# A small GpSimd multiply placed between the semaphore wait and the indirect DMAs in token dispatch and expert write-back

A Trainium2 kernel in raw Bass, reviewed for correctness before it was run.

## The reference

~~~python
import numpy as np
import jax
import jax.numpy as jnp
def _softmax(x, axis=-1):
    return jax.nn.softmax(x, axis=axis)
def _gelu(x):
    return jax.nn.gelu(x, approximate=True)
def _silu(x):
    return jax.nn.silu(x)
def _sigmoid(x):
    return jax.nn.sigmoid(x)
def _layernorm(x, axis=-1, eps=1e-05):
    m = jnp.mean(x, axis=axis, keepdims=True)
    v = jnp.var(x, axis=axis, keepdims=True)
    return (x - m) / jnp.sqrt(v + eps)
def _scatter_add(tgt, idx, src, axis=0):
    return tgt.at[idx].add(src)
def _segment_sum(src, seg, n):
    return jax.ops.segment_sum(src, seg, n)
kernel_name = 'mk_sandwich_d1_jaxref_r8_e79bdc'
def setup_inputs(seed: int=0):
    np.random.seed(seed)
    _w = jnp.asarray
    def _L0_attn_setup():
        import jax, jax.numpy as jnp
        import numpy as np
        import math
        EMBED_DIM = 256
        HEAD_NUM = 2
        B, S = (2, 512)
        key = jax.random.key(seed)
        ks = jax.random.split(key, 9)
        bf16 = jnp.bfloat16
        d = EMBED_DIM
        scale = 1.0 / math.sqrt(d)
        base = jax.random.normal(ks[0], (B, S, d), dtype=bf16)
        def lin(k):
            kw, kb = jax.random.split(k)
            W = jax.random.uniform(kw, (d, d), dtype=jnp.float32, minval=-scale, maxval=scale).astype(bf16)
            b = jax.random.uniform(kb, (d,), dtype=jnp.float32, minval=-scale, maxval=scale).astype(bf16)
            return (W, b)
        Wq, bq = lin(ks[1])
        Wk, bk = lin(ks[2])
        Wv, bv = lin(ks[3])
        Wo, bo = lin(ks[4])
        return {'base': base, 'Wq': Wq, 'bq': bq, 'Wk': Wk, 'bk': bk, 'Wv': Wv, 'bv': bv, 'Wo': Wo, 'bo': bo}
    _L0_attn_in = _L0_attn_setup()
    def _L0_ffn_setup():
        import jax, jax.numpy as jnp
        import numpy as np
        B, S, H, F, E, K = (2, 128, 256, 688, 8, 2)
        key = jax.random.key(seed)
        k0, k1, k2, k3, k4 = jax.random.split(key, 5)
        x = jax.random.normal(k0, (B, S, H), dtype=jnp.float32)
        router_w = jax.random.normal(k1, (E, H), dtype=jnp.float32) * 0.02
        gate_w = jax.random.normal(k2, (E, F, H), dtype=jnp.float32) * 0.02
        up_w = jax.random.normal(k3, (E, F, H), dtype=jnp.float32) * 0.02
        down_w = jax.random.normal(k4, (E, H, F), dtype=jnp.float32) * 0.02
        return {'x': x, 'router_w': router_w, 'gate_w': gate_w, 'up_w': up_w, 'down_w': down_w}
    _L0_ffn_in = _L0_ffn_setup()
    _d = {'L0_attn_base': _L0_attn_in['base'], 'L0_attn_Wq': _L0_attn_in['Wq'], 'L0_attn_bq': _L0_attn_in['bq'], 'L0_attn_Wk': _L0_attn_in['Wk'], 'L0_attn_bk': _L0_attn_in['bk'], 'L0_attn_Wv': _L0_attn_in['Wv'], 'L0_attn_bv': _L0_attn_in['bv'], 'L0_attn_Wo': _L0_attn_in['Wo'], 'L0_attn_bo': _L0_attn_in['bo'], 'L0_ffn_router_w': _L0_ffn_in['router_w'], 'L0_ffn_gate_w': _L0_ffn_in['gate_w'], 'L0_ffn_up_w': _L0_ffn_in['up_w'], 'L0_ffn_down_w': _L0_ffn_in['down_w']}
    _x0 = _d['L0_attn_base']
    _d['L0_attn_base'] = jax.random.normal(jax.random.fold_in(jax.random.key(seed), 1), (16, 256, 256), dtype=_x0.dtype)
    del _x0
    return _d
def reference(L0_attn_base, L0_attn_Wq, L0_attn_bq, L0_attn_Wk, L0_attn_bk, L0_attn_Wv, L0_attn_bv, L0_attn_Wo, L0_attn_bo, L0_ffn_router_w, L0_ffn_gate_w, L0_ffn_up_w, L0_ffn_down_w):
    def _L0_attn_ref(base, Wq, bq, Wk, bk, Wv, bv, Wo, bo):
        import jax, jax.numpy as jnp
        import numpy as np
        import math
        EMBED_DIM = 256
        HEAD_NUM = 2
        B, S = (2, 512)
        H = HEAD_NUM
        b, s, d = base.shape
        hd = d // H
        relu = jax.nn.relu
        q = relu(base @ Wq.T + bq)
        k = relu(base @ Wk.T + bk)
        v = relu(base @ Wv.T + bv)
        def split_heads(x):
            return x.reshape(b, s, H, hd).transpose(0, 2, 1, 3)
        q, k, v = (split_heads(q), split_heads(k), split_heads(v))
        scale = 1.0 / math.sqrt(hd)
        scores = jnp.einsum('bhqd,bhkd->bhqk', q, k) * jnp.asarray(scale, q.dtype)
        attn = jax.nn.softmax(scores, axis=-1)
        y = jnp.einsum('bhqk,bhkd->bhqd', attn, v)
        y = y.transpose(0, 2, 1, 3).reshape(b, s, d)
        y = relu(y @ Wo.T + bo)
        return y.astype(base.dtype)
    def _L0_ffn_ref(x, router_w, gate_w, up_w, down_w):
        import jax, jax.numpy as jnp
        import numpy as np
        B, S, H, F, E, K = (2, 128, 256, 688, 8, 2)
        b, s, h = x.shape
        xf = x.reshape(-1, h)
        logits = xf @ router_w.T
        top_v, top_i = jax.lax.top_k(logits, K)
        probs = jax.nn.softmax(top_v.astype(jnp.float32), axis=-1).astype(logits.dtype)
        combine = jnp.sum(jax.nn.one_hot(top_i, E, dtype=x.dtype) * probs[..., None], axis=1)
        g = jnp.einsum('th,efh->etf', xf, gate_w)
        u = jnp.einsum('th,efh->etf', xf, up_w)
        y = jnp.einsum('etf,ehf->eth', jax.nn.silu(g) * u, down_w)
        out = jnp.einsum('te,eth->th', combine, y)
        return out.reshape(b, s, h)
    x = L0_attn_base
    x = x + _layernorm(_L0_attn_ref(_layernorm(x, axis=-1), L0_attn_Wq, L0_attn_bq, L0_attn_Wk, L0_attn_bk, L0_attn_Wv, L0_attn_bv, L0_attn_Wo, L0_attn_bo), axis=-1)
    x = x + _layernorm(_L0_ffn_ref(_layernorm(x, axis=-1), L0_ffn_router_w, L0_ffn_gate_w, L0_ffn_up_w, L0_ffn_down_w), axis=-1)
    return x
_drawn_inputs = setup_inputs
def setup_inputs(seed=0):
    import zlib
    import numpy as np
    out = dict(_drawn_inputs(seed))
    spreads = {}
    factors = {}
    for name, (base, spread) in spreads.items():
        noise = np.random.default_rng([zlib.crc32(name.encode()), seed]).standard_normal(out[name].shape)
        drawn = base * np.exp(spread * noise) if base else spread * noise
        out[name] = jnp.asarray(drawn.astype(out[name].dtype))
    for name, factor in factors.items():
        out[name] = (out[name] * factor).astype(out[name].dtype)
    return out
~~~

## The kernel before

This version passed the check below.

Parts that the change does not touch are left out, as marked.

~~~python
import concourse.bass as bass
from concourse import mybir
from contextlib import ExitStack
BATCHES, SEQ, DIM, HEADS = 16, 256, 256, 2
HEAD_DIM = DIM // HEADS
EXPERTS, FFN, TOP_K = 8, 688, 2
P = 128
TOKENS = BATCHES * SEQ
ROW_TILES = SEQ // P
CHUNKS = DIM // P
SLOTS = TOKENS * TOP_K
MOE_TILES = (SLOTS + EXPERTS * (P - 1)) // P
REGION = TOKENS + P
DUMMY_ROW = EXPERTS * REGION
ROW_WORDS = DIM // 2 + 2
NOWHERE = 1 << 20
HALF = FFN // 2
PIECES = (128, 128, HALF - 256)
PARTS = 3
EPS = 1e-5
TAIL_ROWS = 4
TAIL_GROUPS = TOKENS // (P * TAIL_ROWS)
def build(nc, base, wqT, wkT, wvT, woT, bq, bk, bv, bo, routerT, gate_up, down, out):
    fp32, bf16, i32 = mybir.dt.float32, mybir.dt.bfloat16, mybir.dt.int32
    ALU, ACT, AX = mybir.AluOpType, mybir.ActivationFunctionType, mybir.AxisListType
    dispatched = nc.dram_tensor("dispatched", [DUMMY_ROW + P, ROW_WORDS], i32, kind="Internal").ap()
    expert_out = nc.dram_tensor("expert_out", [SLOTS, DIM], fp32, kind="Internal").ap()
    residual = nc.dram_tensor("residual", [TOKENS, DIM], bf16, kind="Internal").ap()
    ctx = ExitStack()
    with ctx:
        def sb(name, shape, dt):
            return ctx.enter_context(nc.sbuf_tensor(name, shape, dt))
        def pb(name):
            return ctx.enter_context(nc.psum_tensor(name, [P, 512], fp32))
        def sem(name):
            return ctx.enter_context(nc.semaphore(name))
        gu_w = sb("gu_w", [P, EXPERTS * CHUNKS * PARTS, 2 * FFN], bf16)
        down_w = sb("down_w", [P, EXPERTS, 6 * DIM], fp32)
        stage = sb("stage", [P, 2 * FFN], fp32)
        payload = sb("payload", [P, 8, ROW_WORDS], i32)
        attn_w = sb("attn_w", [P, 4, CHUNKS, DIM], bf16)
        qk_bias = sb("qk_bias", [P, 2, HEADS], bf16)
        qk_biasf = sb("qk_biasf", [P, 2, HEADS], fp32)
        row_bias = sb("row_bias", [P, 2, DIM], bf16)
        router32 = sb("router32", [P, CHUNKS, EXPERTS], fp32)
        router_w = sb("router_w", [P, PARTS, CHUNKS, EXPERTS], bf16)
        identf = sb("identf", [P, P], fp32)
        ident = sb("ident", [P, P], bf16)
        before = sb("before", [P, P], bf16)
        ones = sb("ones", [P, P], bf16)
        y_buf = sb("y_buf", [P, 3, DIM], fp32)
        xT_buf = sb("xT_buf", [P, 3, CHUNKS, P], bf16)
        meta = sb("meta", [P, 3, 2], i32)
        hT = sb("hT", [P, 2, 3, P], fp32)
        ln_stats = sb("ln_stats", [P, 3, ROW_TILES, 6], fp32)
        ln_mv = sb("ln_mv", [P, 3, ROW_TILES, 2], bf16)
        ln_var = sb("ln_var", [P, 3, ROW_TILES], bf16)
        ln_std = sb("ln_std", [P, 3, ROW_TILES], bf16)
        ln_inv = sb("ln_inv", [P, 3, ROW_TILES], fp32)
        ln_sum = sb("ln_sum", [P, 3, ROW_TILES], fp32)
        ln_mean = sb("ln_mean", [P, 3, ROW_TILES], bf16)
        half = sb("half", [P, ROW_TILES], bf16)
        minus_half = sb("minus_half", [P, TAIL_ROWS], fp32)
        tail_var = sb("tail_var", [P, 2, TAIL_ROWS], fp32)
        sm_max = sb("sm_max", [P, 4], fp32)
        sm_total = sb("sm_total", [P, 4], fp32)
        sm_sum = sb("sm_sum", [P, 4], bf16)
        sm_inv = sb("sm_inv", [P, 4], fp32)
        logits = sb("logits", [P, ROW_TILES, EXPERTS], fp32)
        above = sb("above", [P, ROW_TILES, EXPERTS, EXPERTS], fp32)
        level = sb("level", [P, ROW_TILES, EXPERTS, EXPERTS], fp32)
        lower = sb("lower", [P, EXPERTS, EXPERTS], fp32)
        rank = sb("rank", [P, ROW_TILES, EXPERTS], fp32)
        chosen = sb("chosen", [P, ROW_TILES, TOP_K, EXPERTS], fp32)
        picked = sb("picked", [P, ROW_TILES, TOP_K, EXPERTS], fp32)
        picked2 = sb("picked2", [P, ROW_TILES, TOP_K, EXPERTS], fp32)
        top = sb("top", [P, ROW_TILES, TOP_K], fp32)
        gap = sb("gap", [P, ROW_TILES], fp32)
        gap_exp = sb("gap_exp", [P, ROW_TILES], fp32)
        denom = sb("denom", [P, ROW_TILES], fp32)
        prob = sb("prob", [P, ROW_TILES, TOP_K], fp32)
        mask = sb("mask", [P, ROW_TILES, EXPERTS], bf16)
        count = sb("count", [P, 2, EXPERTS], bf16)
        place = sb("place", [P, ROW_TILES, EXPERTS], fp32)
        region_start = sb("region_start", [P, EXPERTS], fp32)
        slotf = sb("slotf", [P, ROW_TILES, TOP_K], fp32)
        slot = sb("slot", [P, 2, ROW_TILES * TOP_K], i32)
        dest = sb("dest", [P, ROW_TILES, TOP_K], i32)
        pad_place = sb("pad_place", [P, EXPERTS], fp32)
        pad_slot = sb("pad_slot", [P, EXPERTS], i32)
        pad_row = sb("pad_row", [P, ROW_WORDS], i32)
        total = sb("total", [P, EXPERTS], fp32)
        tile_first = sb("tile_first", [1, 32], fp32)
        tiles_of = sb("tiles_of", [1, EXPERTS], fp32)
        tiles_upto = sb("tiles_upto", [1, EXPERTS], fp32)
        tile_no = sb("tile_no", [1, MOE_TILES], fp32)
        tile_expert = sb("tile_expert", [1, MOE_TILES], fp32)
        tile_skipped = sb("tile_skipped", [1, MOE_TILES], fp32)
        tile_local = sb("tile_local", [1, MOE_TILES], fp32)
        tile_rowf = sb("tile_rowf", [1, MOE_TILES], fp32)
        table = sb("table", [1, 2, MOE_TILES], i32)
        tail_stats = sb("tail_stats", [P, 2, TAIL_ROWS, 6], fp32)
        tail_mv = sb("tail_mv", [P, 2, TAIL_ROWS, 2], fp32)
        tail_inv = sb("tail_inv", [P, 2, TAIL_ROWS], fp32)
        tail_shift = sb("tail_shift", [P, 2, TAIL_ROWS], fp32)
        work = down_w[:, EXPERTS // 2:, :].rearrange("p e n -> p (e n)").bitcast(bf16)
        used = [0]
        def carve(n):
            used[0] += n
            return work[:, used[0] - n:used[0]]
        def carve2(n):
            return carve(2 * n).rearrange("p (b n) -> p b n", b=2)
        W = ROW_TILES * DIM
        x_in, x_again, x1 = carve2(W), carve2(W), carve2(W)
        q_sb, k_sb, v_sb = carve2(W), carve2(W), carve2(W)
        xn, xnT, oo, yT, xfT = carve(W), carve(W), carve(W), carve(W), carve(W)
        probs, probsT = carve(4 * SEQ), carve(4 * SEQ)
        def rows(ap):
            return ap.rearrange("p (t d) -> p t d", t=ROW_TILES)
        gated = stage[:, 0:FFN].rearrange("p (a n) -> p a n", a=2)
        hidden = stage[:, FFN:2 * FFN].rearrange("p (a n) -> p a n", a=2)
        reached = stage[0:1, 0:MOE_TILES * EXPERTS].rearrange("p (j e) -> p j e", e=EXPERTS)
        passed = stage[0:1, MOE_TILES * EXPERTS:2 * MOE_TILES * EXPERTS].rearrange("p (j e) -> p j e", e=EXPERTS)
        filled = stage[0:1, 0:EXPERTS * 32].rearrange("p (e i) -> p e i", i=32)
        TW = TAIL_ROWS * DIM
        over = gu_w[:, :, :].rearrange("p a n -> p (a n)")
        tail_y = over[:, 0:TAIL_GROUPS * 2 * TW * 2].bitcast(fp32).rearrange(
            "p (g k r d) -> p g k r d", g=TAIL_GROUPS, k=TOP_K, d=DIM)
        tail_x = over[:, TAIL_GROUPS * 4 * TW:TAIL_GROUPS * 5 * TW].rearrange(
            "p (g r d) -> p g r d", g=TAIL_GROUPS, d=DIM)
        tail_xs = over[:, TAIL_GROUPS * 5 * TW:TAIL_GROUPS * 5 * TW + 4 * TW].bitcast(fp32).rearrange(
            "p (g r d) -> p g r d", g=2, d=DIM)
        bank = [pb(f"bank{n}") for n in range(8)]
        ps_xT = bank[0][:, :].bitcast(bf16)[:, 0:512].rearrange("p (c t) -> p c t", c=CHUNKS)
        ps_xfT = bank[0][:, :].bitcast(bf16)[:, 512:1024].rearrange("p (c t) -> p c t", c=CHUNKS)
        ps_q, ps_k = bank[1][:, :], bank[2][:, :]
        ps_s = [bank[3][:, :], bank[4][:, :]]
        ps_pT = bank[5][:, :].bitcast(bf16)
        ps_y = bank[6][:, :]
        ps_o = bank[7][:, :]
        ps_logits = bank[7][:, 0:ROW_TILES * EXPERTS]
        ps_place = bank[7][:, 64:64 + ROW_TILES * EXPERTS]
        ps_total = bank[7][:, 128:128 + EXPERTS]
        ps_gate, ps_up = [bank[0], bank[2]], [bank[1], bank[3]]
        ps_hT, ps_out, ps_x = [bank[4], bank[5]], bank[6], bank[7]
        s_const = sem("s_const")
        s_ident = sem("s_ident")
        s_attn_w = sem("s_attn_w")
        s_small = sem("s_small")
        s_prep = sem("s_prep")
        s_router = sem("s_router")
        s_x = [sem(f"s_x_in{n}") for n in range(2)]
        s_xa = [sem(f"s_x_again{n}") for n in range(2)]
        s_xn = sem("s_xn")
        s_xT_ps = sem("s_xT_ps")
        s_xT = sem("s_xT")
        s_var = [sem(f"s_var{n}") for n in range(3)]
        s_root = [sem(f"s_root{n}") for n in range(3)]
        s_tvar, s_troot = sem("s_tvar"), sem("s_troot")
        s_q_ps, s_k_ps, s_v_ps = sem("s_q_ps"), sem("s_k_ps"), sem("s_v_ps")
        s_q_raw, s_k_raw, s_v_raw = sem("s_q_raw"), sem("s_k_raw"), sem("s_v_raw")
        s_q, s_k, s_v = sem("s_q"), sem("s_k"), sem("s_v")
        s_v_sum = sem("s_v_sum")
        s_s_ps, s_s = sem("s_s_ps"), sem("s_s")
        s_sub, s_exp, s_p = sem("s_sub"), sem("s_exp"), sem("s_p")
        s_pT_ps, s_pT = sem("s_pT_ps"), sem("s_pT")
        s_y_ps, s_y = sem("s_y_ps"), sem("s_y")
        s_o_ps, s_o = sem("s_o_ps"), sem("s_o")
        s_x1, s_x1_saved = sem("s_x1"), [sem(f"s_x1_saved{n}") for n in range(2)]
        s_xf, s_xfT_ps, s_xfT = sem("s_xf"), sem("s_xfT_ps"), sem("s_xfT")
        s_lg_ps, s_mask = sem("s_lg_ps"), sem("s_mask")
        s_gap, s_gexp = sem("s_gap"), sem("s_gexp")
        s_place_ps, s_slot = sem("s_place_ps"), sem("s_slot")
        s_sent = [sem(f"s_sent{n}") for n in range(2)]
        s_stage, s_hi, s_r1, s_mid, s_lo = sem("s_stage"), sem("s_hi"), sem("s_r1"), sem("s_mid"), sem("s_lo")
        s_down = sem("s_down")
        c_ln1, c_sm, c_out, c_rt = sem("c_ln1"), sem("c_sm"), sem("c_out"), sem("c_rt")
        s_total_ps, s_pad, s_pad_sent, s_table = sem("s_total_ps"), sem("s_pad"), sem("s_pad_sent"), sem("s_table")
# ... lines 179 to 218 left out
                    tile(3 * r + 1 + n, (1 + n) % 3)
            tile(MOE_TILES - 1, (MOE_TILES - 1) % 3)
        assert (MOE_TILES - 2) % 3 == 0
        block = ctx.enter_context(nc.Block())
        @block.sync
        def _(sp):
            base_rows = base.rearrange("b (t p) d -> b p t d", p=P)
            for n, w in enumerate((wqT, wkT, wvT, woT)):
                sp.dma_start(attn_w[:, n, :, :], w.rearrange("(c p) n -> p c n", p=P)).then_inc(s_attn_w, 16)
            def load_x(b, buf):
                if not (isinstance(b, int) and b < 2):
                    wait(sp, s_xn, b - 1)
                sp.dma_start(rows(x_in[:, buf, :]), base_rows[b]).then_inc(s_x[buf], 16)
            load_x(0, 0)
            sp.dma_start(qk_bias[:, 0, :], bq.rearrange("(h p) -> p h", p=P),
                         allow_slow_non_contiguous=True).then_inc(s_small, 16)
            sp.dma_start(qk_bias[:, 1, :], bk.rearrange("(h p) -> p h", p=P),
                         allow_slow_non_contiguous=True).then_inc(s_small, 16)
            sp.dma_start(row_bias[:, 0, :], bv.rearrange("(a d) -> a d", a=1).to_broadcast([P, DIM])
                         ).then_inc(s_small, 16)
            sp.dma_start(row_bias[:, 1, :], bo.rearrange("(a d) -> a d", a=1).to_broadcast([P, DIM])
                         ).then_inc(s_small, 16)
            sp.dma_start(router32[:, :, :], routerT.rearrange("(c p) e -> p c e", p=P)).then_inc(s_small, 16)
            load_x(1, 1)
            def round_(i, par):
                if has(i, 2):
                    wait(sp, s_x1, i - 2)
                    sp.dma_start(rows(x_again[:, par, :]), base_rows[i - 2]).then_inc(s_xa[par], 16)
                if has(i, 0):
                    wait(sp, s_lo, i)
                    sp.dma_start(stage[:, :], gate_up[i]).then_inc(s_stage, 16)
                if has(i, 2):
                    wait(sp, s_x1, i - 1)
                    sp.dma_start(residual[bass.ds((i - 2) * SEQ, SEQ), :].rearrange("(t p) d -> p t d", p=P),
                                 rows(x1[:, par, :])).then_inc(s_x1_saved[par], 16)
            round_(0, 0)
            round_(1, 1)
            sp.dma_start(down_w[:, 0:EXPERTS // 2, :], down[0:EXPERTS // 2, :, :].rearrange("e p n -> p e n")
                         ).then_inc(s_down, 16)
            with sp.Fori(1, BATCHES // 2) as pair:
                load_x(2 * pair, 0)
                round_(2 * pair, 0)
                load_x(2 * pair + 1, 1)
                round_(2 * pair + 1, 1)
            round_(BATCHES, 0)
            round_(BATCHES + 1, 1)
            sp.wait_ge(s_table, 2)
            for n in range(2):
                sp.wait_ge(s_x1_saved[n], 16 * BATCHES // 2)
            sp.wait_ge(s_lg_ps, BATCHES)
            sp.dma_start(down_w[:, EXPERTS // 2:, :], down[EXPERTS // 2:, :, :].rearrange("e p n -> p e n")
                         ).then_inc(s_down, 16)
            for n in range(2):
                sp.wait_ge(s_sent[n], 16 * ROW_TILES * TOP_K * BATCHES // 2)
            sp.wait_ge(s_pad_sent, 16 * (EXPERTS + 1))
            def load_rows(j, buf):
                if not (isinstance(j, int) and j < 3):
                    wait(sp, s_meta, j - 2)
                row = sp.value_load(table[0:1, 0, bass.ds(j, 1)], min_val=0, max_val=DUMMY_ROW)
                sp.dma_start(payload[:, buf, :], dispatched[bass.ds(row, P), :]).then_inc(s_pay[buf], 16)
            for j in range(3):
                load_rows(j, j)
            with sp.Fori(1, MOE_TILES // 3) as r:
                for n in range(3):
                    load_rows(3 * r + n, n)
            for j in range(MOE_TILES // 3 * 3, MOE_TILES):
                load_rows(j, j % 3)
            tok = residual.rearrange("(g p r) d -> g p r d", p=P, r=TAIL_ROWS)
            eo = expert_out.rearrange("(k g p r) d -> g p k r d", k=TOP_K, p=P, r=TAIL_ROWS)
            of = out.rearrange("(g p r) d -> g p r d", p=P, r=TAIL_ROWS)
            sp.wait_ge(s_gu[1], MOE_TILES)
            for g in range(TAIL_GROUPS):
                sp.dma_start(tail_x[:, g], tok[g]).then_inc(s_tx[g], 16)
            for n in range(3):
                sp.wait_ge(s_scat[n], 16 * len(range(n, MOE_TILES, 3)))
            for g in range(TAIL_GROUPS):
                for k in range(TOP_K):
                    sp.dma_start(tail_y[:, g, k], eo[g, :, k]).then_inc(s_ty[g], 16)
            for g in range(TAIL_GROUPS):
                sp.wait_ge(s_tdone, g + 1)
                sp.dma_start(of[g], tail_y[:, g, 0]).then_inc(s_stored, 16)
            sp.wait_ge(s_stored, 16 * TAIL_GROUPS)
        @block.gpsimd
        def _(pool):
            pool.memset(ones[:, :], 1.0).then_inc(s_const, 1)
            pool.memset(half[:, :], 0.5).then_inc(s_const, 1)
            pool.memset(minus_half[:, :], -0.5).then_inc(s_const, 1)
            pool.memset(ident[:, :], 0.0).then_inc(s_ident, 1)
            pool.memset(identf[:, :], 0.0).then_inc(s_ident, 1)
            pool.memset(before[:, :], 1.0).then_inc(s_ident, 1)
            pool.memset(lower[:, :, :], 1.0).then_inc(s_ident, 1)
            pool.memset(pad_row[:, :], 0).then_inc(s_ident, 1)
            pool.wait_ge(s_ident, 5)
            for m in (ident, identf):
                pool.affine_select(out=m[:, :], in_=m[:, :], compare_op=ALU.not_equal, fill=1.0, base=0,
                                   pattern=[[-1, P]], channel_multiplier=1).then_inc(s_const, 1)
            pool.affine_select(out=before[:, :], in_=before[:, :], compare_op=ALU.is_gt, fill=0.0, base=0,
                               pattern=[[1, P]], channel_multiplier=-1).then_inc(s_const, 1)
            pool.affine_select(out=lower[:, :, :], in_=lower[:, :, :], compare_op=ALU.is_gt, fill=0.0, base=0,
                               pattern=[[1, EXPERTS], [-1, EXPERTS]], channel_multiplier=0).then_inc(s_const, 1)
            pool.memset(pad_row[:, DIM // 2:DIM // 2 + 1], NOWHERE).then_inc(s_const, 1)
            pool.memset(count[:, 0, :], 0.0).then_inc(s_const, 1)
            pool.iota(dest[:, :, :], pattern=[[P, ROW_TILES], [TOKENS, TOP_K]], base=0,
                      channel_multiplier=1).then_inc(s_const, 1)
            pool.iota(region_start[:, :], pattern=[[REGION, EXPERTS]], base=0, channel_multiplier=0,
                      allow_small_or_imprecise_dtypes=True).then_inc(s_const, 1)
            pool.iota(pad_place[:, :], pattern=[[REGION, EXPERTS]], base=0, channel_multiplier=1,
                      allow_small_or_imprecise_dtypes=True).then_inc(s_const, 1)
            pool.iota(tile_first[:, :], pattern=[[P, 32]], base=0, channel_multiplier=0,
                      allow_small_or_imprecise_dtypes=True).then_inc(s_const, 1)
            pool.iota(tile_no[:, :], pattern=[[1, MOE_TILES]], base=0, channel_multiplier=0,
                      allow_small_or_imprecise_dtypes=True).then_inc(s_const, 1)
            pool.wait_ge(s_const, CONSTS)
            pool.dma_start(dispatched[DUMMY_ROW:DUMMY_ROW + P, :], pad_row[:, :]).then_inc(s_pad_sent, 16)
            last_row, last_slot = pool.to_reg(DUMMY_ROW - 1), pool.to_reg(SLOTS - 1)
            def dispatch(b, par):
                pool.wait_ge(s_slot, b + 1)
                for t in range(ROW_TILES):
                    for k in range(TOP_K):
                        n = t * TOP_K + k
                        pool.indirect_dma_start(
                            out=dispatched, out_offset=bass.IndirectOffsetOnAxis(ap=slot[:, par, n:n + 1], axis=0),
                            in_=payload[:, par * 4 + n, :], in_offset=None,
                            bounds_check=last_row, oob_is_err=False).then_inc(s_sent[par], 16)
            def root(which, b):
                pool.wait_ge(s_var[which], b + 1)
                pool.tensor_tensor(ln_std[:, which, :], ln_var[:, which, :], half[:, :], ALU.pow
                                   ).then_inc(s_root[which], 1)
            def round_(i, par):
                if has(i, 0):
                    root(0, i)
                if has(i, 2):
                    root(1, i - 2)
                    root(2, i - 2)
                if has(i, 3):
                    dispatch(i - 3, 1 - par)
            for i in range(3):
                round_(i, i % 2)
            round_(3, 1)
            with pool.Fori(2, BATCHES // 2) as pair:
                round_(2 * pair, 0)
                round_(2 * pair + 1, 1)
            for i in range(BATCHES, BATCHES + 3):
                round_(i, i % 2)
            pool.wait_ge(s_pad, 1)
            for e in range(EXPERTS):
                pool.indirect_dma_start(
                    out=dispatched, out_offset=bass.IndirectOffsetOnAxis(ap=pad_slot[:, e:e + 1], axis=0),
                    in_=pad_row[:, :], in_offset=None,
                    bounds_check=last_row, oob_is_err=False).then_inc(s_pad_sent, 16)
            def send_back(j, buf):
                pool.wait_ge(s_out, j + 1)
                pool.indirect_dma_start(
                    out=expert_out, out_offset=bass.IndirectOffsetOnAxis(ap=meta[:, buf, 0:1], axis=0),
                    in_=y_buf[:, buf, :], in_offset=None,
                    bounds_check=last_slot, oob_is_err=False).then_inc(s_scat[buf], 16)
            expert_tiles(pool, send_back)
            for g in range(TAIL_GROUPS):
                pool.wait_ge(s_tvar, g + 1)
                pool.tensor_tensor(tail_inv[:, g % 2, :], tail_var[:, g % 2, :], minus_half[:, :], ALU.pow
                                   ).then_inc(s_troot, 1)
        @block.scalar
        def _(act):
            act.wait_ge(s_small, 16 * 5)
            act.activation(qk_biasf[:, :, :], qk_bias[:, :, :], ACT.Copy).then_inc(s_prep, 1)
            def round_(i, par):
                other = 1 - par
                if has(i, 2):
                    act.wait_ge(s_o_ps, i - 1)
                    wait(act, s_xf, i - 2)
                    act.activation(oo[:, :], ps_o, ACT.Copy).then_inc(s_o, 1)
                if has(i, 1):
                    wait(act, s_pT_ps, i - 1)
                    for n in range(2):
                        act.wait_ge(s_s_ps, 2 * i - 1 + n)
                        act.activation(probs[:, n * 512:(n + 1) * 512], ps_s[n], ACT.Copy).then_inc(s_s, 1)
                    act.wait_ge(s_sub, i)
                    act.activation(probs[:, :], probs[:, :], ACT.Exp).then_inc(s_exp, 1)
                if has(i, 0):
                    act.wait_ge(s_xT_ps, i + 1)
                    wait(act, s_v_ps, i)
                    act.activation(xnT[:, :], ps_xT.rearrange("p c t -> p (c t)"), ACT.Copy).then_inc(s_xT, 1)
                    wait(act, s_s_ps, 2 * (i - 1))
                    for raw, ps, dst, done in ((s_q_ps, ps_q, q_sb, s_q_raw), (s_k_ps, ps_k, k_sb, s_k_raw)):
                        act.wait_ge(raw, i + 1)
                        act.activation(dst[:, par, :], ps, ACT.Copy).then_inc(done, 1)
                    wait(act, s_y_ps, i - 1)
                    act.wait_ge(s_v_ps, i + 1)
                    act.activation(v_sb[:, par, :], ps_q, ACT.Copy).then_inc(s_v_raw, 1)
                    act.wait_ge(s_stage, 16 * (i + 1))
                    act.activation(gu_w[:, bass.ds(i * PARTS, 1), :].rearrange("p a n -> p (a n)"),
                                   stage[:, :], ACT.Copy).then_inc(s_hi, 1)
                if has(i, 1):
                    act.wait_ge(s_y_ps, i)
                    wait(act, s_o_ps, i - 1)
                    act.activation(yT[:, :], ps_y, ACT.Copy).then_inc(s_y, 1)
                if has(i, 2):
                    act.wait_ge(s_xfT_ps, i - 1)
                    wait(act, s_lg_ps, i - 2)
                    act.activation(xfT[:, :], ps_xfT.rearrange("p c t -> p (c t)"), ACT.Copy).then_inc(s_xfT, 1)
                if has(i, 0):
                    act.wait_ge(s_r1, i + 1)
                    act.activation(gu_w[:, bass.ds(i * PARTS + 1, 1), :].rearrange("p a n -> p (a n)"),
                                   stage[:, :], ACT.Copy).then_inc(s_mid, 1)
                if has(i, 2):
                    act.wait_ge(s_gap, i - 1)
                    act.activation(gap_exp[:, :], gap[:, :], ACT.Exp).then_inc(s_gexp, 1)
            attention_rounds(act, round_)
            def weighted_out(j, buf, sent):
                act.wait_ge(s_out_ps, j + 1)
                act.wait_ge(s_meta, j + 1)
                wait(act, s_scat[buf], sent)
                act.activation(y_buf[:, buf, :], ps_out[:, 0:DIM], ACT.Copy,
                               scale=meta[:, buf, 1:2].bitcast(fp32)).then_inc(s_out, 1)
            def tile(j):
                for n in range(2):
                    act.wait_ge(s_gu[n], j + 1)
                    wait(act, s_h[n], j)
                    act.activation(gated[:, n, :], ps_gate[n][:, 0:HALF], ACT.Silu).then_inc(s_gated[n], 1)
            tile(0)
            with act.Fori(0, (MOE_TILES - 2) // 3) as r:
                for n in range(3):
                    tile(3 * r + 1 + n)
                    weighted_out(3 * r + n, n, 16 * r)
            last = MOE_TILES - 1
            tile(last)
            for j in (last - 1, last):
                weighted_out(j, j % 3, 16 * (j // 3))
            for g in range(TAIL_GROUPS):
                act.wait_ge(s_tx[g], 16)
                act.wait_ge(s_tshift, g + 1)
                wait(act, s_tdone, g - 1)
                for r in range(TAIL_ROWS):
                    ins = act.activation(tail_xs[:, g % 2, r, :], tail_x[:, g, r, :], ACT.Identity,
                                         bias=tail_shift[:, g % 2, r:r + 1])
                ins.then_inc(s_txs, 1)
        @block.tensor
        def _(pe):
            pe.wait_ge(s_const, CONSTS)
            pe.wait_ge(s_attn_w, 16 * 4)
            def transpose_rows(dst, src):
                for c in range(CHUNKS):
                    for t in range(ROW_TILES):
                        last = pe.transpose(dst[:, c, t * P:(t + 1) * P], src(t, c), ident[:, :])
                return last
            def round_(i, par):
                other = 1 - par
                xT3 = xnT[:, :].rearrange("p (c t) -> p c t", c=CHUNKS)
                if has(i, 2):
                    pe.wait_ge(s_y, i - 1)
                    wait(pe, s_slot, i - 2)
                    y3 = yT[:, :].rearrange("p (c t) -> p c t", c=CHUNKS)
                    for t in range(ROW_TILES):
                        for c in range(CHUNKS):
                            last = pe.matmul(ps_o[:, t * DIM:(t + 1) * DIM], y3[:, c, t * P:(t + 1) * P],
                                             attn_w[:, 3, c, :], start=(c == 0), stop=(c == CHUNKS - 1))
                    last.then_inc(s_o_ps, 1)
                if has(i, 1):
                    pe.wait_ge(s_q, i)
                    pe.wait_ge(s_k, i)
                    wait(pe, s_s, 2 * (i - 1))
                    for h in range(HEADS):
                        for t in range(ROW_TILES):
                            last = pe.matmul(ps_s[h][:, t * SEQ:(t + 1) * SEQ],
                                             q_sb[:, other, h * SEQ + t * P:h * SEQ + (t + 1) * P],
                                             k_sb[:, other, h * SEQ:(h + 1) * SEQ], start=True, stop=True)
                        last.then_inc(s_s_ps, 1)
                if has(i, 0):
# ... lines 487 to 623 left out
        def _(dve):
# ... lines 625 to 635 left out
            def norm_stats(link, which, src):
# ... lines 637 to 642 left out
                link(ins)
                dve.tensor_scalar(ln_mean[:, which, :], ln_sum[:, which, :], 0.5, None, ALU.mult)
                dve.tensor_scalar(ln_var[:, which, :], ln_mv[:, which, :, 1], EPS_BF16, None, ALU.add
                                  ).then_inc(s_var[which], 1)
            def norm_rows(link, which, b, src, dsts, centred):
# ... lines 648 to 653 left out
                for d in dsts:
                    for t in range(ROW_TILES):
                        ins = dve.tensor_scalar(d(t), centred[:, t, :], ln_inv[:, which, t:t + 1], None, ALU.mult)
                return ins
            def softmax_differences(i, other, link):
                dve.wait_ge(s_s, 2 * i)
                link(dve.tensor_scalar(probs[:, :], probs[:, :], SCALE_BF16, None, ALU.mult))
                p4 = probs[:, :].rearrange("p (u n) -> p u n", u=4)
                link(dve.tensor_reduce(sm_max[:, :], p4, AX.X, ALU.max))
# ... lines 663 to 665 left out
            def softmax_quotients(i, link):
# ... lines 667 to 671 left out
                for u in range(4):
                    ins = dve.tensor_scalar(p4[:, u, :], p4[:, u, :], sm_inv[:, u:u + 1], None, ALU.mult)
                ins.then_inc(s_p, 1)
            def projections(i, par):
# ... lines 676 to 707 left out
            def route(i, par, link):
# ... lines 709 to 716 left out
                for t in range(ROW_TILES):
                    ins = dve.tensor_tensor(level[:, t], level[:, t], lower[:, :, :], ALU.mult)
                link(ins)
                link(dve.tensor_tensor(above[:, :, :, :], above[:, :, :, :], level[:, :, :, :], ALU.max))
# ... lines 721 to 725 left out
                for k in range(TOP_K):
                    ins = dve.tensor_tensor(picked[:, :, k, :], chosen[:, :, k, :], logits[:, :, :], ALU.mult)
                link(ins)
                link(dve.tensor_reduce(top[:, :, :], picked[:, :, :, :], AX.X, ALU.add))
                dve.tensor_tensor(gap[:, :], top[:, :, 1], top[:, :, 0], ALU.subtract).then_inc(s_gap, 1)
            def send(i, par, link):
# ... lines 732 to 735 left out
                for k in range(TOP_K):
                    ins = dve.tensor_tensor(picked2[:, :, k, :], chosen[:, :, k, :], place[:, :, :], ALU.mult)
                link(ins)
                link(dve.tensor_reduce(slotf[:, :, :], picked2[:, :, :, :], AX.X, ALU.add))
# ... lines 740 to 744 left out
                link(dve.reciprocal(prob[:, :, 0], denom[:, :]))
                link(dve.tensor_tensor(prob[:, :, 1], prob[:, :, 0], gap_exp[:, :], ALU.mult))
                pay = payload[:, par * 4:par * 4 + 4, :]
                dve.tensor_copy(pay[:, :, DIM // 2 + 1].bitcast(fp32), prob[:, :, :].rearrange("p t k -> p (t k)"))
# ... lines 749 to 820 left out
            link(dve.tensor_tensor(reached, tile_no[0:1, :].unsqueeze(2).to_broadcast(jt),
                                   tiles_upto[0:1, :].unsqueeze(1).to_broadcast(jt), ALU.is_ge))
            dve.tensor_tensor(passed, reached, tiles_of[0:1, :].unsqueeze(1).to_broadcast(jt), ALU.mult)
            link(dve.tensor_reduce(tile_expert[:, :], reached, AX.X, ALU.add))
            link(dve.tensor_reduce(tile_skipped[:, :], passed, AX.X, ALU.add))
            link(dve.tensor_tensor(tile_local[:, :], tile_no[:, :], tile_skipped[:, :], ALU.subtract))
            link(dve.tensor_scalar(tile_local[:, :], tile_local[:, :], float(P), None, ALU.mult))
            link(dve.tensor_scalar(tile_rowf[:, :], tile_expert[:, :], float(REGION), None, ALU.mult))
            link(dve.tensor_tensor(tile_rowf[:, :], tile_rowf[:, :], tile_local[:, :], ALU.add))
            dve.tensor_scalar(table[:, 0, :], tile_rowf[:, :], float(DUMMY_ROW), None, ALU.min
# ... lines 831 to 840 left out
            def multiply(j, n):
                dve.wait_ge(s_gated[n], j + 1)
                wait(dve, s_hT_ps[n], j)
                dve.tensor_tensor(hidden[:, n, :], gated[:, n, :], ps_up[n][:, 0:HALF], ALU.mult
                                  ).then_inc(s_h[n], 1)
            def hidden_in(j, n):
# ... lines 847 to 867 left out
            for g in range(TAIL_GROUPS):
# ... lines 869 to 880 left out
                dve.scalar_tensor_tensor(tail_shift[:, g % 2, :], tail_mv[:, g % 2, :, 0], -1.0,
                                         tail_inv[:, g % 2, :], ALU.mult, ALU.mult).then_inc(s_tshift, 1)
                dve.wait_ge(s_txs, g + 1)
                for r in range(TAIL_ROWS):
                    ins = dve.scalar_tensor_tensor(tail_y[:, g, 0, r, :], tail_y[:, g, 0, r, :],
                                                   tail_inv[:, g % 2, r:r + 1], tail_xs[:, g % 2, r, :],
                                                   ALU.mult, ALU.add)
                ins.then_inc(s_tdone, 1)
CONSTS = 14
EPS_BF16 = 1.0013580322265625e-05
SCALE_BF16 = 0.08837890625
LN_LINKS, SM_LINKS, OUT_LINKS, RT_LINKS = 4, 5, 11, 17
def kernel(**inputs):
# ... lines 894 to 918 left out
    for name, a in arrays.items():
        a = _np.ascontiguousarray(a)
        named[f"in_{name}_dram"] = a
        args.append(nc.dram_tensor(f"in_{name}_dram", a.shape, _mybir.dt.from_np(a.dtype), kind="ExternalInput").ap())
    out = nc.dram_tensor("out_dram", (TOKENS, DIM), _mybir.dt.float32, kind="ExternalOutput").ap()
# ... lines 924 to 927 left out
~~~

## The change

The GpSimd stream waits on a semaphore and then issues indirect DMAs, in `dispatch` for the routed rows and in `send_back` for the expert outputs. The change puts a tiny elementwise instruction, `carry_wait`, right after each of those waits, so that an ordinary compute instruction takes the wait and the DMA behind it is issued without one. The instruction multiplies the constant tile `half` by itself into a new scratch tile `pace`, which nothing reads. The routed data, the offsets and every semaphore count are meant to stay as they were.

~~~diff
--- before.py
+++ after.py
@@ -59,8 +59,9 @@
         ln_inv = sb("ln_inv", [P, 3, ROW_TILES], fp32)
         ln_sum = sb("ln_sum", [P, 3, ROW_TILES], fp32)
         ln_mean = sb("ln_mean", [P, 3, ROW_TILES], bf16)
         half = sb("half", [P, ROW_TILES], bf16)
+        pace = sb("pace", [P, ROW_TILES], bf16)
         minus_half = sb("minus_half", [P, TAIL_ROWS], fp32)
         tail_var = sb("tail_var", [P, 2, TAIL_ROWS], fp32)
         sm_max = sb("sm_max", [P, 4], fp32)
         sm_total = sb("sm_total", [P, 4], fp32)
@@ -330,10 +331,13 @@
                       allow_small_or_imprecise_dtypes=True).then_inc(s_const, 1)
             pool.wait_ge(s_const, CONSTS)
             pool.dma_start(dispatched[DUMMY_ROW:DUMMY_ROW + P, :], pad_row[:, :]).then_inc(s_pad_sent, 16)
             last_row, last_slot = pool.to_reg(DUMMY_ROW - 1), pool.to_reg(SLOTS - 1)
+            def carry_wait():
+                pool.tensor_tensor(pace[:, :], half[:, :], half[:, :], ALU.mult)
             def dispatch(b, par):
                 pool.wait_ge(s_slot, b + 1)
+                carry_wait()
                 for t in range(ROW_TILES):
                     for k in range(TOP_K):
                         n = t * TOP_K + k
                         pool.indirect_dma_start(
@@ -367,8 +371,9 @@
                     in_=pad_row[:, :], in_offset=None,
                     bounds_check=last_row, oob_is_err=False).then_inc(s_pad_sent, 16)
             def send_back(j, buf):
                 pool.wait_ge(s_out, j + 1)
+                carry_wait()
                 pool.indirect_dma_start(
                     out=expert_out, out_offset=bass.IndirectOffsetOnAxis(ap=meta[:, buf, 0:1], axis=0),
                     in_=y_buf[:, buf, :], in_offset=None,
                     bounds_check=last_slot, oob_is_err=False).then_inc(s_scat[buf], 16)
~~~

## The check

The check is the build for the chip, then a run in the instruction-level simulator with its race detector on. The run must end, and the outputs must be finite and agree with the reference within bounds. The ways it can end:

A. it passes
B. a data race: two accesses to the same memory (SBUF, PSUM or DRAM) that nothing orders, a PSUM bank conflict among them
C. a semaphore race: a wait that different increments can meet, or an increment or clear that is not ordered with a wait and can change what the wait sees
D. deadlock or hang: instructions wait on each other for ever, whether the build finds the cycle, the simulator stops, or the run times out
E. NaN or inf turns up in an output or on the way
F. wrong values: finite, but they differ from the reference by more than the check allows
G. a read of memory that was never written or still holds another tile's data, or an access out of bounds
H. the build refuses the kernel: no space, an operand or instruction that the hardware rules do not allow, or a check of the builder such as low-precision accumulation
I. the chip stops the program with an error

## The review, before the run

The change adds one SBUF tensor and one GpSimd instruction at two call sites. No wait, increment or DMA is moved or removed.

**The new write to `pace`.** This is the place that deserves the least trust. `pool.tensor_tensor(pace[:, :], half[:, :], half[:, :], ALU.mult)` carries no `then_inc`, and every call writes the same 4 bytes per partition. Call it P.
- In the steady attention rounds, the increments of `root(1, ...)` follow P in the queue. DVE must consume that root before it can raise `s_var[2]`, and `root(2, ...)` waits for that. Given in-order completion on GpSimd, successive P writes are therefore ordered.
- Rounds 17 and 18 have no root between `dispatch(14)` and `dispatch(15)`, so nothing there signals that P has completed.
- In `send_back`, P for tile j+1 waits on `s_out >= j+2`. The matching ACT step waits on `s_scat[buf]` only for the scatter three tiles earlier. Adjacent P writes are ordered only by the GpSimd queue.

What remains is a write after a write on one engine, over identical partitions, with nobody reading. The Trainium skill's "GPSIMD Engine Reference" warns about an instruction that reads partitions another core wrote in the preceding one. Here core k rewrites only its own 16 partitions, each core takes its instructions in order, and the value is always 0.25. A detector that demands a semaphore even for this pair would report it. The kernel's visible `link` chains serve read-after-write, so they do not settle that question.

**Read of `half`.** It is written by `pool.memset(half[:, :], 0.5).then_inc(s_const, 1)`. The `s_const` increments are 3 memsets, 4 affine selects, 2 further memsets and 5 iotas, which is 14 = `CONSTS`. `pool.wait_ge(s_const, CONSTS)` precedes every `carry_wait`. No visible code writes `half` again, and `root` only reads it on the same engine. Safe.

**Does the wait still guard the DMAs?** `pool.wait_ge(s_slot, b + 1)` comes first, then the multiply, then four DMAs. Before the change, DMAs two to four already relied on an earlier wait in the queue. Now all four do, and the stream is still in order. `slot`, `payload`, `meta` and `y_buf` stay behind the same producer increments. Safe.

**Register-valued waits.** Inside `Fori`, `b + 1` and `j + 1` are register expressions. `root` already has a register-valued wait directly before a `tensor_tensor`, so the pattern is known to build.

**Counts.** `s_sent` still gets 4 × 16 per batch, `s_scat` 16 per tile and `s_pad_sent` 16 × 9. `s_slot` and `s_out` are unchanged. P increments nothing, so no wait can be met by a wrong increment.

**Deadlock.** P waits for nothing beyond the wait that already stood before it, and nobody waits for P. Safe.

**Operands.** All three operands are `[P, 2]` bf16 SBUF tiles starting at partition 0, the shape `root` uses with `ALU.pow`. There is no PSUM operand and no reduction. Safe.

**Space.** With `MOE_TILES` = 71, the tensors sum to about 210,750 bytes per partition, or about 211,230 if each is rounded to 32 bytes. The Trainium skill's "SBUF — State Buffer" gives roughly 208 KiB usable, which is 212,992. `pace` costs 4 to 32 bytes. It may move later tensors by 4 bytes, which keeps fp32 and int32 alignment. Safe.

**Numerics and uninitialised reads.** `pace` is never read and aliases none of the `carve` views or the tail's `over` view. The outputs should be unchanged.

The forecast rests on same-queue rewrites of a dead scratch tile counting as ordered.

A 66%, B 25%, C 2%, D 1%, E 0.5%, F 1%, G 1%, H 3%, I 0.5%.

Forecast: A

## The result

The version failed with a data race.

~~~text
RaceCondition: Single-core race (core 0)
WRITE(pace) without proper synchronization with prior op WRITE(pace) which is Pool instruction #144, but this WRITE is only synchronized with Pool instructions through #143.
Prior Instruction I-451 :  PL TensorTensor wait:S[s_slot]>=15 out=[dt.bfloat16@pace_set:[[2, 128], [1, 2]]] in=[dt.bfloat16@half_set:[[2, 128], [1, 2]], dt.bfloat16@half_set:[[2, 128], [1, 2]]] op=AluOpType.mult 
Current Instruction I-457 :  PL TensorTensor wait:S[s_slot]>=16 out=[dt.bfloat16@pace_set:[[2, 128], [1, 2]]] in=[dt.bfloat16@half_set:[[2, 128], [1, 2]], dt.bfloat16@half_set:[[2, 128], [1, 2]]] op=AluOpType.mult 
~~~

## The repair

A later version passed the same check. Against the failing version:

~~~diff
--- before.py
+++ after.py
@@ -54,19 +54,19 @@
         hT = sb("hT", [P, 2, 3, P], fp32)
         ln_stats = sb("ln_stats", [P, 3, ROW_TILES, 6], fp32)
         ln_mv = sb("ln_mv", [P, 3, ROW_TILES, 2], bf16)
         ln_var = sb("ln_var", [P, 3, ROW_TILES], bf16)
         ln_std = sb("ln_std", [P, 3, ROW_TILES], bf16)
         ln_inv = sb("ln_inv", [P, 3, ROW_TILES], fp32)
         ln_sum = sb("ln_sum", [P, 3, ROW_TILES], fp32)
         ln_mean = sb("ln_mean", [P, 3, ROW_TILES], bf16)
         half = sb("half", [P, ROW_TILES], bf16)
-        pace = sb("pace", [P, ROW_TILES], bf16)
+        pace = sb("pace", [P, 1], bf16)
         minus_half = sb("minus_half", [P, TAIL_ROWS], fp32)
         tail_var = sb("tail_var", [P, 2, TAIL_ROWS], fp32)
         sm_max = sb("sm_max", [P, 4], fp32)
         sm_total = sb("sm_total", [P, 4], fp32)
         sm_sum = sb("sm_sum", [P, 4], bf16)
         sm_inv = sb("sm_inv", [P, 4], fp32)
         logits = sb("logits", [P, ROW_TILES, EXPERTS], fp32)
         above = sb("above", [P, ROW_TILES, EXPERTS, EXPERTS], fp32)
         level = sb("level", [P, ROW_TILES, EXPERTS, EXPERTS], fp32)
@@ -151,18 +151,19 @@
         s_prep = sem("s_prep")
         s_router = sem("s_router")
         s_x = [sem(f"s_x_in{n}") for n in range(2)]
         s_xa = [sem(f"s_x_again{n}") for n in range(2)]
         s_xn = sem("s_xn")
         s_xT_ps = sem("s_xT_ps")
         s_xT = sem("s_xT")
         s_var = [sem(f"s_var{n}") for n in range(3)]
         s_root = [sem(f"s_root{n}") for n in range(3)]
+        s_paced = sem("s_paced")
         s_tvar, s_troot = sem("s_tvar"), sem("s_troot")
         s_q_ps, s_k_ps, s_v_ps = sem("s_q_ps"), sem("s_k_ps"), sem("s_v_ps")
         s_q_raw, s_k_raw, s_v_raw = sem("s_q_raw"), sem("s_k_raw"), sem("s_v_raw")
         s_q, s_k, s_v = sem("s_q"), sem("s_k"), sem("s_v")
         s_v_sum = sem("s_v_sum")
         s_s_ps, s_s = sem("s_s_ps"), sem("s_s")
         s_sub, s_exp, s_p = sem("s_sub"), sem("s_exp"), sem("s_p")
         s_pT_ps, s_pT = sem("s_pT_ps"), sem("s_pT")
         s_y_ps, s_y = sem("s_y_ps"), sem("s_y")
@@ -326,23 +327,24 @@
             pool.iota(pad_place[:, :], pattern=[[REGION, EXPERTS]], base=0, channel_multiplier=1,
                       allow_small_or_imprecise_dtypes=True).then_inc(s_const, 1)
             pool.iota(tile_first[:, :], pattern=[[P, 32]], base=0, channel_multiplier=0,
                       allow_small_or_imprecise_dtypes=True).then_inc(s_const, 1)
             pool.iota(tile_no[:, :], pattern=[[1, MOE_TILES]], base=0, channel_multiplier=0,
                       allow_small_or_imprecise_dtypes=True).then_inc(s_const, 1)
             pool.wait_ge(s_const, CONSTS)
             pool.dma_start(dispatched[DUMMY_ROW:DUMMY_ROW + P, :], pad_row[:, :]).then_inc(s_pad_sent, 16)
             last_row, last_slot = pool.to_reg(DUMMY_ROW - 1), pool.to_reg(SLOTS - 1)
-            def carry_wait():
-                pool.tensor_tensor(pace[:, :], half[:, :], half[:, :], ALU.mult)
+            def carry_wait(earlier):
+                wait(pool, s_paced, earlier)
+                pool.tensor_tensor(pace[:, :], half[:, 0:1], half[:, 0:1], ALU.mult).then_inc(s_paced, 1)
             def dispatch(b, par):
                 pool.wait_ge(s_slot, b + 1)
-                carry_wait()
+                carry_wait(b)
                 for t in range(ROW_TILES):
                     for k in range(TOP_K):
                         n = t * TOP_K + k
                         pool.indirect_dma_start(
                             out=dispatched, out_offset=bass.IndirectOffsetOnAxis(ap=slot[:, par, n:n + 1], axis=0),
                             in_=payload[:, par * 4 + n, :], in_offset=None,
                             bounds_check=last_row, oob_is_err=False).then_inc(s_sent[par], 16)
             def root(which, b):
                 pool.wait_ge(s_var[which], b + 1)
@@ -366,19 +368,19 @@
                 round_(i, i % 2)
             pool.wait_ge(s_pad, 1)
             for e in range(EXPERTS):
                 pool.indirect_dma_start(
                     out=dispatched, out_offset=bass.IndirectOffsetOnAxis(ap=pad_slot[:, e:e + 1], axis=0),
                     in_=pad_row[:, :], in_offset=None,
                     bounds_check=last_row, oob_is_err=False).then_inc(s_pad_sent, 16)
             def send_back(j, buf):
                 pool.wait_ge(s_out, j + 1)
-                carry_wait()
+                carry_wait(BATCHES + j)
                 pool.indirect_dma_start(
                     out=expert_out, out_offset=bass.IndirectOffsetOnAxis(ap=meta[:, buf, 0:1], axis=0),
                     in_=y_buf[:, buf, :], in_offset=None,
                     bounds_check=last_slot, oob_is_err=False).then_inc(s_scat[buf], 16)
             expert_tiles(pool, send_back)
             for g in range(TAIL_GROUPS):
                 pool.wait_ge(s_tvar, g + 1)
                 pool.tensor_tensor(tail_inv[:, g % 2, :], tail_var[:, g % 2, :], minus_half[:, :], ALU.pow
                                    ).then_inc(s_troot, 1)
~~~

## Which parts matter

Each of these was run through the same check:

- only the part of the repair at lines 63 to 63 (from `pace = sb("pace", [P, ROW_TILES], bf16)`) of the failing version: was refused by the build ("AssertionError: tensor_tensor free size mismatch: AP[0] has 1 elements per partition, AP[1] has 2 elements per partition /   line 361, in _: round_(3, 1) /   line 358, in round_: dispatch(i - 3, 1 - par)")
- only the part of the repair at lines 160 to 160 (from `s_tvar, s_troot = sem("s_tvar"), sem("s_troot")`) of the failing version: failed with a data race, as before
- the repair without its part at lines 63 to 63 (from `pace = sb("pace", [P, ROW_TILES], bf16)`) of the failing version: was refused by the build ("AssertionError: tensor_tensor free size mismatch: AP[0] has 2 elements per partition, AP[1] has 1 elements per partition /   line 363, in _: round_(3, 1) /   line 360, in round_: dispatch(i - 3, 1 - par)")
- the repair without its part at lines 335 to 339 (from `def carry_wait():`) of the failing version: was refused by the build ("AssertionError: tensor_tensor free size mismatch: AP[0] has 1 elements per partition, AP[1] has 2 elements per partition /   line 362, in _: round_(3, 1) /   line 359, in round_: dispatch(i - 3, 1 - par)")

## Why

**Fault.** `carry_wait` issues `pool.tensor_tensor(pace[:, :], half[:, :], half[:, :], ALU.mult)`. It writes the same bytes of `pace` on every call and carries no `then_inc`, so in this kernel its completion can be learned only through a later GpSimd compute instruction that does signal. Where no such signal reaches GpSimd before the next call, two writes to `pace` are ordered only by their place in one queue, and the race detector does not accept that.

**Order of events.** The two instructions in the message wait on `s_slot` for 15 and 16. The wait is `pool.wait_ge(s_slot, b + 1)`, so b is 14 and 15. The call is `dispatch(i - 3, 1 - par)`, so i is 17 and 18, the last two trips of `for i in range(BATCHES, BATCHES + 3)`.

- In round 17 GpSimd issues `root(1, 15)` and `root(2, 15)`, then writes `pace` for batch 14, then issues four indirect DMAs.
- Round 18 would call roots for batch 16, which does not exist. It goes straight to the wait for 16 and writes `pace` again.
- Slot 16 depends on batch 15's last normalisation, and so on `root(2, 15)`. That root precedes the first `pace` write, so the wait proves nothing about that write.

This fits "only synchronized with Pool instructions through #143" while the prior write is #144. That #143 is `root(2, 15)` is inferred from code order.

**Why not earlier.** In a steady round, `root(1, ...)` follows the previous `pace` write in the queue. DVE consumes its increment before raising `s_var[2]`, and `root(2, ...)` waits for that before the next `pace` write. This chain is read from the visible code and the data flow, since most of the DVE round is left out.

**Second place.** `send_back` has the same shape. In the code shown, `s_out` for tile j+1 does not depend on the `pace` write of tile j. The run stopped at the dispatch pair, so no report for `send_back` is shown.

**Repair.** The working lines are `.then_inc(s_paced, 1)` and `wait(pool, s_paced, earlier)`, with `s_paced` declared and the two arguments supplied. The counts fit. `dispatch(b)` has b calls before it, giving waits of 0 to 15. `send_back(j)` has 16 + j before it, matching `carry_wait(BATCHES + j)`. Each write now waits for completion of all earlier ones, which is a real ordering and not a way round the detector.

**Width.** The narrowing of `pace` to `[P, 1]` and the `half[:, 0:1]` operands go together. With only one side changed the build refuses with "free size mismatch". By reasoning they have no part in the race, because one column rewritten without a signal has the same conflict.

**What the runs settle.** Declaring `s_paced` alone fails with a data race as before. The other partial runs were refused by the build over the width mismatch, so they say nothing about ordering. The semaphore with the old width throughout is not run, and neither are the narrow tile and narrow operands together without the semaphore. That the wait is the cure rests on the tool message, the counts and the passing whole repair.

## On a chip

Probably no harm: `pace` is never read in the code shown and every write stores 0.25, so the order of the writes cannot show in an output. The Trainium skill's GPSIMD Engine Reference also says that each core starts the next instruction as soon as it finishes its own share of the previous one, on its own 16 partitions. This rests on that page and the code; no chip run is shown.

## The review in hindsight

The review named the cause and the exact place, then chose another letter. "Rounds 17 and 18 have no root between `dispatch(14)` and `dispatch(15)`, so nothing there signals that P has completed" is what the tool reported.

The wrong step was to set that aside because "each core takes its instructions in order, and the value is always 0.25". That answers whether the hardware would be harmed. The check asks whether something orders the two writes, and the review assumed without support that same-queue rewrites of a dead tile count as ordered.

It also said "The kernel's visible `link` chains serve read-after-write, so they do not settle that question." A closer precedent was visible. `pool.memset(pad_row[:, :], 0).then_inc(s_ident, 1)` is one of the five increments counted by `pool.wait_ge(s_ident, 5)`, and only after that wait does GpSimd issue `pool.memset(pad_row[:, DIM // 2:DIM // 2 + 1], NOWHERE)`. That is a pure write after a write on one engine, and the kernel covers it with a semaphore. It does not prove the rule, since the affine selects need the same wait, but the count of 5 includes `pad_row`. It should have moved the forecast towards B.

The remaining checks, on the read of `half`, the existing counts, deadlock and space, were not contradicted.

## What to carry to other kernels

When an instruction is added only for its place in the queue, treat its scratch output as a real buffer. If it is written more than once on GpSimd, check that each write is covered by a completion signal that reaches the engine, or by an explicit drain, before the next write: this race detector asked for such an order even on the same engine, with the same value and with no reader. Walk the last trips of a pipeline as well as the steady ones, because a neighbour's semaphore that orders the writes in the middle may be absent in the drain rounds.
